# A change to a kernel

A Trainium2 kernel in Tile. Each change is traced through the code before it is run; then its result is given, and at the end why.

## The inputs

From the reference program:

~~~python
kernel_name = 'mk_adj_resnorm_d2_adj_256_572df4'
def setup_inputs(seed: int = 0):
    np.random.seed(seed)
    _w = jnp.asarray
    def _rec_inputs():
        import jax
        import jax.numpy as jnp
        _gk = jax.random.key(seed)
        x = -0.0002928 + 1 * jax.random.normal(jax.random.fold_in(_gk, 1), (16, 1024, 256), jnp.float32)
        _a = jax.random.bernoulli(jax.random.fold_in(_gk, 2), 0.015625, (1024, 1024))
        _a = jnp.logical_or(_a, jnp.swapaxes(_a, -1, -2))
        _a = jnp.logical_or(_a, jnp.eye(1024, dtype=bool))
        _af = _a.astype(jnp.float32)
        _af = _af * jax.random.uniform(jax.random.fold_in(_gk, 3), (1024, 1024), jnp.float32, 0.05, 5.06092)
        adj = _af
        return x, adj
    x, adj = _rec_inputs()
    def _L0_gnn_setup():
        import jax, jax.numpy as jnp
        import numpy as np
        HEADS = 4
        key = jax.random.key(seed)
        k1, k2, k3 = jax.random.split(key, 3)
        B, N, C = (16, 1024, 256)
        x = jax.random.normal(k1, (B, N, C), dtype=jnp.float32)
        para = jnp.ones((1, C, 32, 32), dtype=jnp.float32)
        adj = jax.random.normal(k2, (N, N), dtype=jnp.float32)
        kv_w = jax.random.normal(k3, (C, 2 * C), dtype=jnp.float32) * 0.02
        return {'x': x, 'para': para, 'adj': adj, 'kv_w': kv_w}
    _L0_gnn_all = _L0_gnn_setup()
    _L0_gnn_in = {k: v for k, v in _L0_gnn_all.items() if k in ('para', 'kv_w', )}
    del _L0_gnn_all
    def _L1_gnn_setup():
        import jax, jax.numpy as jnp
        import numpy as np
        N = 6890
        B = 32
        IN_DIM = 256
        HID_DIM = 128
        def _make_adj(key):
            a = jax.random.uniform(key, (N, N), dtype=jnp.float32)
            a = (a < 0.001).astype(jnp.float32)
            a = jnp.maximum(a, a.T)
            deg = jnp.sum(a, axis=1, keepdims=True)
            return a / jnp.maximum(deg, 1.0)
        def _graph_conv(x, adj, w_loop, w_neigh, b):
            loop = jnp.einsum('bnd,dh->bnh', x, w_loop)
            neigh = jnp.einsum('nm,bmh->bnh', adj, jnp.einsum('bnd,dh->bnh', x, w_neigh))
            return loop + neigh + b
        key = jax.random.key(seed)
        k = jax.random.split(key, 8)
        s1 = 1.0 / np.sqrt(IN_DIM)
        s2 = 1.0 / np.sqrt(HID_DIM)
        return {'x': jax.random.normal(k[0], (B, N, IN_DIM), dtype=jnp.float32), 'adj': _make_adj(k[1]), 'w1_loop': jax.random.normal(k[2], (IN_DIM, HID_DIM), dtype=jnp.float32) * s1, 'w1_neigh': jax.random.normal(k[3], (IN_DIM, HID_DIM), dtype=jnp.float32) * s1, 'b1': jnp.zeros((HID_DIM,), dtype=jnp.float32), 'w2_loop': jax.random.normal(k[4], (HID_DIM, IN_DIM), dtype=jnp.float32) * s2, 'w2_neigh': jax.random.normal(k[5], (HID_DIM, IN_DIM), dtype=jnp.float32) * s2, 'b2': jnp.zeros((IN_DIM,), dtype=jnp.float32)}
    _L1_gnn_all = _L1_gnn_setup()
    _L1_gnn_in = {k: v for k, v in _L1_gnn_all.items() if k in ('w1_loop', 'w1_neigh', 'b1', 'w2_loop', 'w2_neigh', 'b2', )}
    del _L1_gnn_all
    return {
        "x": x,
        "adj": adj,
        "L0_gnn_para": _L0_gnn_in["para"],
        "L0_gnn_kv_w": _L0_gnn_in["kv_w"],
        "L1_gnn_w1_loop": _L1_gnn_in["w1_loop"],
        "L1_gnn_w1_neigh": _L1_gnn_in["w1_neigh"],
        "L1_gnn_b1": _L1_gnn_in["b1"],
        "L1_gnn_w2_loop": _L1_gnn_in["w2_loop"],
        "L1_gnn_w2_neigh": _L1_gnn_in["w2_neigh"],
        "L1_gnn_b2": _L1_gnn_in["b2"],
    }
~~~

## The kernel

This version passes the check below. Parts that the changes do not touch are left out, as marked.

~~~python
import math
from contextlib import ExitStack
import concourse.bass as bass
import concourse.tile as tile
from concourse import mybir
from concourse.bass import ts
from concourse.masks import make_identity
from concourse._compat import with_exitstack
F32 = mybir.dt.float32
I32 = mybir.dt.int32
AF = mybir.ActivationFunctionType
ALU = mybir.AluOpType
# ... lines 13 to 28 left out
):
    nc = tc.nc
    B, N, C = x.shape
    P = 128
    NT = N // P
    NC = C // P
    HEADS = 4
    HD = C // HEADS
    HID = w1_loop.shape[1]
    FB = 512
    NJ = N // FB
# ... lines 40 to 45 left out
    ROWS = 31
    S = 32
    NB = N // S
    LIFT = 32.0
    UNITS = [(pair, j) for pair in range(NC) for j in range(NJ)]
    Q = P // S
    const = ctx.enter_context(tc.tile_pool(name="const", bufs=1))
    xpool = ctx.enter_context(tc.tile_pool(name="xpool", bufs=3))
    work = ctx.enter_context(tc.tile_pool(name="work", bufs=1))
    small = ctx.enter_context(tc.tile_pool(name="small", bufs=4))
    psum = ctx.enter_context(tc.tile_pool(name="psum", bufs=2, space=bass.MemoryType.PSUM))
    dram = ctx.enter_context(tc.tile_pool(name="dram", bufs=2, space=bass.MemoryType.DRAM))
    def big_psum(name):
        return psum.tile([P, N], F32, tag="big", name=name, bufs=3)
    def half_psum(name):
        return big_psum(name)[:, 0:FB]
    def bank_psum(name):
        return psum.tile([P, FB], F32, tag="bank", name=name, bufs=2)
    def load_x(b, name):
        xb = xpool.tile([P, NT, C], F32, tag="x", name=f"x_{name}")
        nc.sync.dma_start(out=xb, in_=x[b].rearrange("(t p) c -> p t c", p=P))
        return xb
    def row_tile(name):
        return work.tile([P, N], F32, tag="row", name=name, bufs=ROWS)
    def load_blocked(b, name):
        tiles = []
        for cc in range(NC):
            t = row_tile(f"xB_{name}_{cc}")
            for a in range(Q):
                c0 = cc * P + a * S
                nc.sync.dma_start(
                    out=t[a * S:(a + 1) * S, :].rearrange("k (bn r) -> k bn r", r=S),
                    in_=x[b, :, c0:c0 + S].rearrange("(bn k) r -> k bn r", k=S))
            tiles.append(t)
        return tiles
    x_first = xpool.tile([P, NT, C], F32, tag="x", name="x_0")
    kvw_sb = const.tile([P, NC, 2 * C], F32, name="kvw_sb")
# ... lines 83 to 85 left out
    for eng, cols in (nc.scalar, slice(0, C)), (nc.sync, slice(C, 2 * C)):
        eng.dma_start(out=kvw_sb[:, :, cols], in_=kv_w[:, cols].rearrange("(cc p) f -> p cc f", p=P))
    w1l_sb = const.tile([P, NC, HID], F32, name="w1l_sb")
    w1n_sb = const.tile([P, NC, HID], F32, name="w1n_sb")
    w2l_sb = const.tile([HID, C], F32, name="w2l_sb")
    w2n_sb = const.tile([HID, C], F32, name="w2n_sb")
    b1_sb = const.tile([HID, 1], F32, name="b1_sb")
    b2_sb = const.tile([P, C], F32, name="b2_sb")
    kv_sums = dram.tile([P, N], F32, tag="kv_sums", name="kv_sums", bufs=1)
    def sum_kv_weights():
        t = row_tile("kv_sums")
# ... lines 97 to 104 left out
    def load_weights():
# ... lines 106 to 110 left out
        nc.sync.dma_start(out=b2_sb, in_=b2.rearrange("(o f) -> o f", o=1).to_broadcast([P, C]))
# ... lines 112 to 115 left out
    ident = const.tile([P, P], F32, name="ident")
    make_identity(nc, ident)
    neg_half = const.tile([P, NB], F32, name="neg_half")
    nc.gpsimd.memset(neg_half, -0.5)
    ones_sb = const.tile([P, 1], F32, name="ones_sb")
    nc.gpsimd.memset(ones_sb, 1.0)
    fold = const.tile([P, Q, S], F32, name="fold")
# ... lines 123 to 128 stand in the diff
    far_adj = {n: dram.tile([2, P, N], F32, tag=f"adj_{n}", name=f"adjT_{n}", bufs=1)
               for n in (*QUARTERS.values(), 1, 2, 3, 4)}
    def fetch(n, name):
        rows = []
        for h in range(2):
            rows.append(row_tile(f"adj_{n}_{name}_{h}"))
            nc.sync.dma_start(out=rows[h], in_=far_adj[n][h])
        return rows
# ... lines 137 to 141 left out
    def fetch_quarters(name, ready=None):
        return {ij: (ready or {}).get(n) or fetch(n, name) for ij, n in QUARTERS.items()}
    def adj_block(i, j, k, quarters):
        return of_rows(quarters[i, j], k)
    def adj_sums(quarters, k):
        w11, w12, w21, w22 = (of_rows(quarters[ij], k) for ij in QUARTERS)
        t13, t24 = (row_tile(f"adjT_{n}_{k}") for n in (13, 24))
        t = {1: t13[:, 0:FB], 3: t13[:, FB:N], 2: t24[:, 0:FB], 4: t24[:, FB:N]}
# ... lines 150 to 155 left out
    def adj_blocked(mt):
        t = row_tile(f"adjB_{mt}")
        for a in range(Q):
            nc.sync.dma_start(
                out=t[a * S:(a + 1) * S, :].rearrange("k (bn r) -> k bn r", r=S),
                in_=adj[:, mt * P + a * S:mt * P + (a + 1) * S].rearrange("(bn k) r -> k bn r", k=S))
        return t
    def channel_major(blocked, name):
        dst = work.tile([P, NC, N], F32, tag="xT", name=name, bufs=2)
        for cc in range(NC):
            nc.vector.transpose(dst[:, cc, :], blocked[cc])
# ... lines 167 to 173 stand in the diff
                for cc in range(NC):
                    nc.tensor.transpose(pts[j][cc][:, ts(t - j * TJ, P)], xb[:, t, ts(cc, P)], ident)
            for cc in range(NC):
                (nc.vector.tensor_copy if cc else nc.scalar.copy)(xT[:, cc, ts(j, FB)], pts[j][cc])
# ... lines 178 to 184 stand in the diff
        for t in range(NT):
            nc.tensor.transpose(pc[:, ts(t, P)], c_col[:, t:t + 1].to_broadcast([P, P]), ident)
        c_row = work.tile([P, N], F32, tag="c_row", name="c_row_0")
        nc.scalar.copy(c_row, pc)
        return c_row
    def fold_sums(part, name, psum_tile=bank_psum):
        pm = psum_tile(f"{name}_ps")
        nc.tensor.matmul(pm[:, 0:NB], fold.rearrange("p a k -> p (a k)"), part[:, 0, :], start=True, stop=True)
# ... lines 193 to 210 stand in the diff
            nc.vector.bn_stats(st, xb[:, t, :])
            nc.vector.bn_aggr(mv[:, t, :], st)
    def reciprocal_deviation(mv, name, eps, count=NT):
        rstd = small.tile([P, NT], F32, tag="rstd", name=f"rstd_{name}", bufs=2)[:, 0:count]
        nc.vector.tensor_scalar_add(rstd, mv[:, :, 1], eps)
        nc.gpsimd.tensor_tensor(rstd, rstd, neg_half[:, 0:count], ALU.pow)
        return rstd
    def normalize(mv, rstd, xb, count=NT):
        for t in range(count):
            nc.vector.tensor_scalar(xb[:, t, :], xb[:, t, :], mv[:, t, 0:1], rstd[:, t:t + 1],
                                    op0=ALU.subtract, op1=ALU.mult)
    def layernorm(xb, name):
        mv = small.tile([P, NT, 2], F32, tag="mv", name=f"mv_{name}", bufs=2)
        statistics(mv, xb, range(NT), name)
        normalize(mv, reciprocal_deviation(mv, name, EPS), xb)
    def by_node(t):
        return t.rearrange("p (bn r) -> p bn r", r=S)
    class BlockedNorm:
        def __init__(self, xB, sums, name):
            self.xB, self.sums, self.name = xB, sums, name
        def mean(self):
            mean = small.tile([P, NB], F32, tag="mean", name=f"mean1_{self.name}", bufs=2)
            nc.vector.tensor_scalar_mul(mean, fold_sums(self.sums, f"sum1_{self.name}"), 1.0 / C)
            for cc in range(NC):
                x_cc = by_node(self.xB[cc])
                nc.vector.tensor_sub(x_cc, x_cc, mean.unsqueeze(2).to_broadcast([P, NB, S]))
        def squares(self):
            self.sq = [row_tile(f"sq_{self.name}_{cc}") for cc in range(NC)]
            for cc in range(NC):
                nc.scalar.activation(self.sq[cc], self.xB[cc], AF.Square)
        def sum_squares(self):
            self.part = small.tile([P, NC, NB], F32, tag="part", name=f"sq_part_{self.name}", bufs=2)
            for cc in range(NC):
                nc.vector.tensor_reduce(self.part[:, cc, :], by_node(self.sq[cc]), AX.X, ALU.add)
            join(self.part)
        def variance(self):
            self.rstd = small.tile([P, NB], F32, tag="rstd1", name=f"rstd1_{self.name}", bufs=2)
            nc.vector.tensor_scalar(self.rstd, fold_sums(self.part, f"sum2_{self.name}", half_psum), 1.0 / C, EPS,
                                    op0=ALU.mult, op1=ALU.add)
            nc.gpsimd.tensor_tensor(self.rstd, self.rstd, neg_half, ALU.pow)
        def scale(self):
            for cc in range(NC):
                x_cc = by_node(self.xB[cc])
                nc.vector.tensor_mul(x_cc, x_cc, self.rstd.unsqueeze(2).to_broadcast([P, NB, S]))
        def spread(self):
            self.x1T = channel_major(self.xB, f"x1T_{self.name}")
            self.nodes = nodes = dram.tile([N, C], F32, tag="x1d", name=f"x1d_{self.name}", bufs=3)
            for cc in range(NC):
                for a in range(Q):
                    c0 = cc * P + a * S
                    nc.sync.dma_start(out=nodes[:, c0:c0 + S].rearrange("(bn k) r -> k bn r", k=S),
                                      in_=by_node(self.xB[cc][a * S:(a + 1) * S, :]))
    def keys(b, xT, between=lambda: None):
        kT = work.tile([P, NC, N], F32, tag="kT", name=f"kT_{b}")
        for kb in range(NC):
            pk = big_psum(f"k_ps_{b}_{kb}")
            for j in range(NJ):
# ... lines 268 to 274 left out
    def value_group(b, v, xT, g, copy):
        per = FB // C
        pv = bank_psum(f"v_ps_{b}_{g}")
        for i in range(per):
            for cc in range(NC):
                nc.tensor.matmul(pv[:, ts(i, C)], xT[:, cc, ts(g * per + i, P)], kvw_sb[:, cc, C:2 * C],
                                 start=(cc == 0), stop=(cc == NC - 1))
        copy(v[:, g * per:(g + 1) * per, :], pv.rearrange("p (i c) -> p i c", c=C))
    def values(b, xT, copy=nc.scalar.copy, groups=NT * C // FB):
        v = work.tile([P, NT, C], F32, tag="v", name=f"v_{b}")
# ... lines 285 to 287 left out
    class KeysValues:
        def __init__(self, b, xT):
            self.b, self.xT = b, xT
        def sums(self):
            w11, w12, w21, w22 = (self.xT[:, cc, ts(j, FB)] for cc in range(NC) for j in range(NJ))
            t13, t24 = (row_tile(f"K_{self.b}_{k}") for k in range(2))
            t1, t3, t2, t4 = t13[:, 0:FB], t13[:, FB:N], t24[:, 0:FB], t24[:, FB:N]
# ... lines 295 to 299 left out
        def load(self):
            t = row_tile(f"kv_sums_{self.b}")
            nc.sync.dma_start(out=t, in_=kv_sums)
            self.a = []
            for k in range(2):
                a11, a21, a12, a22 = (kvw_sb[:, cc, ts(2 * k + kb, P)] for cc in range(NC) for kb in range(NC))
                s1, s2, s3, s4 = (t[:, ts(4 * k + n, P)] for n in range(4))
                self.a.append({1: a11, 2: a12, 3: s4, 4: a22, 5: s1, 6: s2, 7: s3})
        def key(self, n, dst, again=False):
            nc.tensor.matmul(dst, self.a[0][n], self.w[n], start=not again, stop=True, skip_group_check=again)
        def value(self, n, dst, again=False):
            for t in range(TJ):
                nc.tensor.matmul(dst[:, ts(t, P)], self.w[n][:, ts(t, P)], self.a[1][n],
                                 start=not again and t == 0, stop=True, skip_group_check=again or t > 0)
        def run(self, between=lambda: None, later=lambda: None):
            b = self.b
            kT = work.tile([P, NC, N], F32, tag="kT", name=f"kT_{b}")
            v = work.tile([P, NT, C], F32, tag="v", name=f"v_{b}")
            def copies(name):
                s12, s34 = (row_tile(f"{name}snap_{b}_{k}") for k in range(2))
                return s12[:, 0:FB], s12[:, FB:N], s34[:, 0:FB], s34[:, FB:N]
# ... lines 321 to 326 left out
            copy, add = nc.scalar.copy, nc.vector.tensor_add
# ... lines 328 to 334 left out
            add(kT[:, 0, 0:FB], p1, k_next)
            self.value(2, v_next)
            add(block(0, 0), tiles(y1), tiles(v_next))
# ... lines 338 to 352 left out
            add(kT[:, 1, FB:N], u3, p7)
            add(block(1, 1), tiles(z3), tiles(y7))
            self.key(3, k_first, again=True)
            copy(kT[:, 0, FB:N], k_first)
# ... lines 357 to 359 left out
            add(kT[:, 1, 0:FB], u1, k_next)
            self.value(4, v_next, again=True)
            add(block(1, 0), tiles(z1), tiles(v_next))
            return kT, v
    class Queries:
        def __init__(self, b, xb):
            self.b, self.xb = b, xb
            self.wg, self.adj = {}, {}
            self.pg = None
        def load(self, t):
            self.adj[t] = row_tile(f"adj_{self.b}_{t}")
            nc.sync.dma_start(out=self.adj[t], in_=adj[t * P:(t + 1) * P, :])
        def load_para(self):
            self.para = []
            for cb in range(NC):
                self.para.append(row_tile(f"para_{self.b}_{cb}"))
                nc.sync.dma_start(out=self.para[cb],
                                  in_=para[:, cb * P:(cb + 1) * P].rearrange("o p a b -> (o p) (a b)"))
        def weigh(self, t):
            self.likeness(t)
            self.times_adj(t)
# ... lines 381 to 387 stand in the diff
            nc.vector.scalar_tensor_tensor(wg, wg, 1.0, self.adj.pop(t), op0=ALU.add, op1=ALU.mult)
        def step(self, t):
            if t == 0:
                self.pg = [big_psum(f"g_ps_{self.b}_{cb}") for cb in range(NC)]
            wg = self.wg.pop(t)
            for cb in range(NC):
                for j in range(NJ):
                    nc.tensor.matmul(self.pg[cb][:, ts(j, FB)], self.xb[:, t, ts(cb, P)], wg[:, ts(j, FB)],
                                     start=(t == 0), stop=(t == NT - 1))
        def end(self):
            qT = work.tile([P, NC, N], F32, tag="qT", name=f"qT_{self.b}")
            for cb in range(NC):
                nc.vector.tensor_mul(qT[:, cb, :], self.pg[cb], self.para[cb])
                nc.scalar.activation(qT[:, cb, :], qT[:, cb, :], AF.Relu, scale=QSCALE)
            return qT
    class FastQueries(Queries):
        def __init__(self, b, xb):
            super().__init__(b, xb)
            self.T = {}
        def block(self, i, j):
            return self.xb[:, j * TJ:(j + 1) * TJ, ts(i, P)]
        def left(self, eng):
            s12, s34 = (row_tile(f"S_{self.b}_{k}").rearrange("p (s t c) -> p s t c", s=2, c=P) for k in range(2))
# ... lines 411 to 414 left out
            self.S = [s12[:, 0], s12[:, 1], s34[:, 0], s34[:, 1]]
        def right(self, k):
            lo, hi = self.wg[k], self.wg[TJ + k]
            h0, h1 = ts(0, FB), ts(1, FB)
            t12 = row_tile(f"T_{self.b}_{k}")
            if k % 2 == 0:
                self.t4 = row_tile(f"T4_{self.b}_{k}")
# ... lines 422 to 427 left out
        def pair(self, k):
# ... lines 429 to 431 left out
        def step(self, k, halfway=None, at=7):
# ... lines 433 to 437 left out
            lo, hi = self.wg.pop(k), self.wg.pop(TJ + k)
            t12, t4 = self.T.pop(k)
            h0, h1 = ts(0, FB), ts(1, FB)
            terms = {1: (self.block(0, 0), lo[:, h0]), 2: (self.block(0, 1), hi[:, h0]), 3: (self.S[3], hi[:, h1]),
                     4: (self.block(1, 1), t4), 5: (self.S[0], t12[:, h0]), 6: (self.S[1], t12[:, h1]),
                     7: (self.S[2], lo[:, h1])}
# ... lines 444 to 448 left out
        def end(self, between, aside):
            qT = work.tile([P, NC, N], F32, tag="qT", name=f"qT_{self.b}")
            u = row_tile(f"U_{self.b}")
            h0, h1 = ts(0, FB), ts(1, FB)
            p = self.p
            add = nc.vector.tensor_add
            p1 = row_tile(f"P1_{self.b}")[:, h0]
            nc.scalar.copy(p1, p[1])
            aside()
            add(u[:, h0], p1, p[6])
            add(qT[:, 0, h0], p1, p[2])
            add(u[:, h1], u[:, h0], p[7])
            add(qT[:, 1, h0], u[:, h1], p[4])
            between()
            add(qT[:, 1, h1], u[:, h1], p[5])
            add(u[:, h0], u[:, h0], p[5])
            add(qT[:, 0, h1], u[:, h0], p[3])
            self.qT = qT
            return qT
        def scale(self):
            for cb in range(NC):
                nc.vector.tensor_mul(self.qT[:, cb, :], self.qT[:, cb, :], self.para[cb])
                nc.scalar.activation(self.qT[:, cb, :], self.qT[:, cb, :], AF.Relu, scale=QSCALE)
    class Attention:
        def __init__(self, b, xB, qT, kT, v):
            self.b, self.xB, self.qT, self.kT, self.v = b, xB, qT, kT, v
# ... lines 475 to 481 stand in the diff
                name = f"s_{b}_{u}_{mt}"
                split = first is not None and (first + mt) % 4 == 2
                if split:
                    halves = [bank_psum(f"{name}_{s}") for s in range(2)]
                else:
                    ps = big_psum(name)
                    halves = [ps[:, ts(s, FB)] for s in range(2)]
                for s in range(2):
                    rows = slice(s * HD, (s + 1) * HD)
                    nc.tensor.matmul(halves[s], self.kT[rows, pair, ts(mt, P)], self.qT[rows, pair, ts(j, FB)],
                                     start=True, stop=True)
                pr = row_tile(f"pr_{b}_{u}_{mt}")
                if split:
                    for s in range(2):
                        nc.scalar.activation(pr[:, ts(s, FB)], halves[s], AF.Exp)
# ... lines 497 to 516 stand in the diff
            prs = self.pr.pop(u)
            for mt in range(NT):
                for s in range(2):
                    nc.tensor.matmul(pav[s * HD:(s + 1) * HD, :],
                                     self.v[:, mt, pair * P + s * HD:pair * P + (s + 1) * HD],
                                     prs[mt][:, ts(s, FB)], start=(mt == 0), stop=(mt == NT - 1))
            self.o[u] = pav
            if turned:
                self.turn(u)
        def turn(self, u):
            name, pav = f"o_{self.b}_{u}", self.o[u]
            self.o[u] = work.tile([P, FB], F32, tag="o", name=name) if u % 2 else row_tile(name)[:, 0:FB]
            nc.vector.transpose(self.o[u], pav)
        def add(self, *units):
            b, half = self.b, FB // S
            u0, n = units[0], len(units)
            pd = bank_psum(f"den_ps_{b}_{u0}")
            den = pd[:, 0:2 * half * n]
            part = [self.parts.pop(u) for u in units][0]
            nc.tensor.matmul(den, fold.rearrange("p a k -> p (a k)"),
                             part[:, u0 % 2:u0 % 2 + n, :].rearrange("p u k -> p (u k)"), start=True, stop=True)
            den = den.rearrange("p (u s h) -> p u s h", u=n, s=2)
            rden = self.rden[:, u0 * half:(u0 + n) * half].rearrange("p (u h) -> p u h", u=n)
            for s in range(2):
                rows = slice(s * HD, (s + 1) * HD)
                nc.vector.reciprocal(rden[rows], den[rows, :, s, :])
            for k, u in enumerate(units):
                pair, j = UNITS[u]
                o = by_node(self.o.pop(u))
                nc.vector.tensor_mul(o, o, rden[:, k, :].unsqueeze(2).to_broadcast([P, half, S]))
                dst = by_node(self.xB[pair][:, ts(j, FB)])
                nc.vector.tensor_add(dst, dst, o)
                nc.vector.tensor_reduce(self.sums[:, pair, ts(j, half)], dst, AX.X, ALU.add)
            if u == len(UNITS) - 1:
                join(self.sums)
        def watch(self):
# ... lines 553 to 555 left out
    def safe_attention(b, xb, qT, kT, v):
        for pair in range(NC):
            for j in range(NJ):
                pav = bank_psum(f"zav_{b}_{pair}_{j}")
                den = small.tile([P, TJ, 2], F32, tag="den", name=f"zden_{b}_{pair}_{j}", bufs=2)
                for s in range(2):
                    rows = slice(s * HD, (s + 1) * HD)
                    probs = []
                    for i in range(TJ):
                        t = j * TJ + i
                        ps = big_psum(f"zs_{b}_{pair}_{t}_{s}")
                        for mj in range(NJ):
                            nc.tensor.matmul(ps[:, ts(mj, FB)], qT[rows, pair, ts(t, P)],
                                             kT[rows, pair, ts(mj, FB)], start=True, stop=True)
                        nmax = small.tile([P, 1], F32, tag="nmax", name=f"znmax_{b}_{pair}_{t}_{s}")
                        nc.vector.tensor_reduce(nmax, ps, AX.X, ALU.max, negate=True)
                        pr = row_tile(f"zpr_{b}_{pair}_{t}_{s}")
                        nc.scalar.activation(pr, ps, AF.Exp, bias=nmax, accum_out=den[:, i, s:s + 1])
                        probs.append(pr)
                    for mt in range(NT):
                        pt = big_psum(f"zpT_ps_{b}_{pair}_{j}_{s}_{mt}")
                        for i in range(TJ):
                            nc.tensor.transpose(pt[:, ts(i, P)], probs[i][:, ts(mt, P)], ident)
                        pT = work.tile([P, FB], F32, tag="row", name=f"zpT_{b}_{pair}_{j}_{s}_{mt}", bufs=ROWS)
                        nc.vector.tensor_copy(pT, pt[:, 0:FB])
                        nc.tensor.matmul(pav[rows, :], v[:, mt, pair * P + s * HD:pair * P + (s + 1) * HD], pT,
                                         start=(mt == 0), stop=(mt == NT - 1))
                oT = row_tile(f"zoT_{b}_{pair}_{j}")[:, 0:FB]
                nc.scalar.copy(oT, pav)
                rden = small.tile([P, TJ, 2], F32, tag="zrden", name=f"zrden_{b}_{pair}_{j}", bufs=2)
                nc.vector.reciprocal(rden, den)
                po = bank_psum(f"zo_ps_{b}_{pair}_{j}")
                for i in range(TJ):
                    nc.tensor.transpose(po[:, ts(i, P)], oT[:, ts(i, P)], ident)
                for i in range(TJ):
                    t = j * TJ + i
                    for s in range(2):
                        cols = slice(pair * P + s * HD, pair * P + (s + 1) * HD)
                        nc.vector.scalar_tensor_tensor(
                            xb[:, t, cols], po[:, i * P + s * HD:i * P + (s + 1) * HD], rden[:, i, s:s + 1],
                            xb[:, t, cols], op0=ALU.mult, op1=ALU.add)
    def blocked_of(xb, name):
        tiles = []
        for cc in range(NC):
            t = row_tile(f"x1B_{name}_{cc}")
            dst = t.rearrange("p (t i r) -> p t i r", i=Q, r=S)
            for i in range(Q):
                for a in range(Q):
                    c0 = cc * P + a * S
                    nc.sync.dma_start(out=dst[a * S:(a + 1) * S, :, i, :], in_=xb[i * S:(i + 1) * S, :, c0:c0 + S])
            tiles.append(t)
        return tiles
    class GraphConv:
        def __init__(self, b, xT, nodes=None, x=None):
            self.b, self.xT, self.nodes, self.x = b, xT, nodes, x
        def load_x(self):
            self.x = xpool.tile([P, NT, C], F32, tag="x", name=f"x1_{self.b}")
            nc.sync.dma_start(out=self.x, in_=self.nodes.rearrange("(t p) c -> p t c", p=P))
        def inner(self):
# ... lines 615 to 620 left out
            self.t1 = row_tile(f"t1_{b}").rearrange("p (t f) -> p t f", f=HID)
# ... lines 622 to 626 left out
        def relu(self, j, src):
            if j == 0:
                self.h1T = row_tile(f"h1T_{self.b}")
            nc.scalar.activation(self.h1T[:, ts(j, FB)], src, AF.Relu, bias=b1_sb, scale=1.0 / LIFT)
        def first(self, quarters, between=None):
            for j in range(NJ):
                ph = half_psum(f"h1_ps_{self.b}_{j}")
                self.loop(ph, j, start=True)
                for mt in range(NT):
                    if (j, mt) == (0, TJ) and between:
                        between()
                    nc.tensor.matmul(ph, self.t1[:, mt, :], adj_block(mt // TJ, j, mt % TJ, quarters),
                                     start=False, stop=(mt == NT - 1))
                self.relu(j, ph)
        def turn_blocks(self):
            h1B = row_tile(f"h1B_{self.b}")
            nc.vector.transpose(h1B, self.h1T)
            self.h1d = dram.tile([N, HID], F32, tag="h1d", name=f"h1d_{self.b}", bufs=2)
# ... lines 645 to 651 left out
        def turn(self, j):
            if j == 0:
                self.h1 = row_tile(f"h1_{self.b}")
            pt = half_psum(f"h1n_ps_{self.b}_{j}")
            for i in range(TJ):
                nc.tensor.transpose(pt[:, ts(i, P)], self.h1T[:, ts(j * TJ + i, P)], ident)
            nc.scalar.copy(self.h1[:, ts(j, FB)], pt)
# ... lines 659 to 697 left out
        def finish_aside(self, dst):
            shift = small.tile([P, NT], F32, tag="shift", name=f"shift_{self.b}", bufs=1)
            nc.vector.scalar_tensor_tensor(shift, self.mv[:, :, 0], -1.0, self.rstd, op0=ALU.mult, op1=ALU.mult)
            for t in range(NT):
                nc.scalar.activation(self.x[:, t, :], self.x[:, t, :], AF.Identity, bias=shift[:, t:t + 1],
                                     scale=self.rstd[:, t:t + 1])
            nc.sync.dma_start(out=dst.rearrange("(t p) c -> p t c", p=P), in_=self.x)
        def ending(self, dst, quarters, aside):
            per = FB // C
            parts, banks = [], {}
            def leave(g, mv, rstd, aside=True):
                rows = self.x[:, g * per:(g + 1) * per, :]
                if aside:
# ... lines 711 to 713 left out
                    for i in range(per):
                        nc.scalar.activation(rows[:, i, :], rows[:, i, :], AF.Identity, bias=shift[:, i:i + 1],
                                             scale=rstd[:, i:i + 1])
# ... lines 717 to 742 left out
    class Joined:
        def __init__(self, c1, c2):
            self.c1, self.c2, self.b = c1, c2, c1.b
            self.far = {}
        def fetch(self, *names):
            for n in names:
                self.far[n] = fetch(n, self.b)
        def left(self, eng):
            t1 = [self.c1.t1[:, j * TJ:(j + 1) * TJ, :] for j in range(2)]
            h1 = [self.c2.h1[:, ts(j, FB)].rearrange("p (t f) -> p t f", f=HID) for j in range(2)]
            s12, s34 = (row_tile(f"R_{self.b}_{k}").rearrange("p (s t f) -> p s t f", s=2, f=HID) for k in range(2))
# ... lines 754 to 758 left out
        def product(self, n, dst, start=False, again=False):
            rows = self.far[{1: "00", 2: "10", 3: "11", 4: 4, 5: 1, 6: 2, 7: 3}[n]]
            for k in range(TJ):
                nc.tensor.matmul(dst, self.x[n][:, k, :], of_rows(rows, k),
                                 start=(start and k == 0), stop=(k == TJ - 1), skip_group_check=again)
        def run(self, between=None):
            c1, c2, b = self.c1, self.c2, self.b
            between = between or {}
            def turn_to(n):
                for f in between.get(n, ()):
                    f()
            first, third, second = (half_psum(f"hu_ps_{b}_{i}") for i in range(3))
            s12, s34 = (row_tile(f"snap_{b}_{k}") for k in range(2))
            p1, u1, u3, p7 = s12[:, 0:FB], s12[:, FB:N], s34[:, 0:FB], s34[:, FB:N]
            c1.loop(third, 0, start=True)
            self.product(1, first, start=True)
            nc.scalar.copy(p1, first)
            turn_to(1)
            self.product(2, third)
            nc.vector.tensor_add(p1, p1, third)
            turn_to(2)
            self.product(6, first, again=True)
            nc.scalar.copy(u1, first)
            c1.relu(0, p1)
            turn_to(6)
            self.product(7, second, start=True)
            nc.scalar.copy(p7, second)
            turn_to(7)
            self.product(5, first, again=True)
            nc.scalar.copy(u3, first)
            turn_to(5)
            self.product(4, second, again=True)
            c2.uT = row_tile(f"uT_{c2.b}")
            nc.vector.tensor_add(c2.uT[:, 0:FB], u1, second)
            nc.gpsimd.tensor_add(c2.uT[:, FB:N], u3, p7)
            turn_to(4)
            c1.loop(first, 1, again=True)
            self.product(3, first, again=True)
            c1.relu(1, first)
            turn_to(3)
    def run():
        idle = bank_psum("idle")
        for _ in range(16):
            nc.tensor.transpose(idle[:, 0:P], ident, ident)
        xT, c_col = prepare_first(x_first)
# ... lines 804 to 809 left out
        tiles = {mt: adj_blocked(mt) for mt in (0, TJ, 1)}
        load_weights()
        def first_weights():
            q.c_row, q.c_col = first_row(c_col), c_col
# ... lines 814 to 820 left out
        xb = load_x(1, "1")
        quarters = {ij: [] for ij in QUARTERS}
        def turn_adj(mts):
            for mt in mts:
                i, k = mt // TJ, mt % TJ
                src = tiles.pop(mt)
                for j in range(NJ):
                    if k % 2 == 0:
                        quarters[i, j].append(row_tile(f"adjT_{i}{j}_{k // 2}"))
# ... lines 830 to 844 left out
        for b in range(B):
            more = b + 1 < B
            att = Attention(b, xB, qT, kT, v)
            c1, c2, c3 = (convs.get(b - k) for k in (1, 2, 3))
            both = Joined(c1, c2) if c2 else None
            if c1 and more:
                xb, blocked = coming
            if c2:
                c2.load_h1()
            if more:
                q = (FastQueries if c1 else Queries)(b + 1, xb)
            def load_next():
                nonlocal coming
                if b + 2 < B:
                    coming = load_x(b + 2, str(b + 2)), load_blocked(b + 2, str(b + 2))
# ... lines 860 to 863 left out
            def two_units(pair, before_first=lambda: None, before_second=lambda: None):
                u = NJ * pair
                att.outputs(u, half_psum, turned=False)
                before_first()
                att.turn(u)
                att.outputs(u + 1, turned=False)
                before_second()
                att.turn(u + 1)
            if more and not c1:
                for u in range(len(UNITS)):
                    att.scores(u)
                    if u:
                        att.add(u - 1)
                    att.outputs(u)
                    if u == 2:
                        for t in range(3):
# ... lines 880 to 891 stand in the diff
                att.add(0)
                att.outputs(1)
                for t in (0, TJ):
                    q.load(t)
                c1.inner()
                q.left(nc.gpsimd)
# ... lines 898 to 901 left out
                c1.first(quarters, lambda: (att.add(1), adj_sums(quarters, 1), adj_sums(quarters, 2), weigh_first()))
                c1.turn_blocks()
                att.scores(2)
                att.outputs(2)
# ... lines 906 to 909 left out
                att.scores(3)
                for t in (2, TJ + 2, 3, TJ + 3):
                    q.load(t)
                for t in (2, TJ + 2, 3, TJ + 3):
                    q.likeness(t)
                q.right(1)
# ... lines 916 to 934 stand in the diff
                          2: (lambda: att.add(0, 1),),
                          6: (lambda: q.likeness(0), lambda: c3 and c3.moments()),
                          7: (lambda: q.likeness(TJ),),
                          5: (weigh_first,),
                          4: (lambda: c3 and c3.finish(out[b - 3]),)})
                c2.last()
                c1.turn_blocks()
                att.both_scores(1)
# ... lines 943 to 946 left out
                    q.likeness(t)
                def weigh_second():
                    q.times_adj(1)
                    q.times_adj(TJ + 1)
                    q.right(1)
                two_units(1, before_second=weigh_second)
# ... lines 953 to 961 stand in the diff
                for t in range(3, NT):
                    q.load(t)
                for t in range(3, NT):
                    q.likeness(t)
                tiles[2] = adj_blocked(2)
                q.times_adj(3)
# ... lines 968 to 970 left out
                att.add(3)
                att.watch()
                for mt in (3, 5, 6, 7):
                    tiles[mt] = adj_blocked(mt)
# ... lines 975 to 978 left out
                norm.mean()
# ... lines 980 to 982 left out
                norm.squares()
                norm.sum_squares()
# ... lines 985 to 988 left out
                norm.variance()
# ... lines 990 to 993 left out
                kT, v = kv.run(later=lambda: (norm.scale(), norm.spread(), turn_adj((2, 3))))
                turn_adj((5, 6, 7))
            elif more:
                q.pair(2)
                q.step(0)
                q.step(1, lambda: att.add(*((2, 3) if both else (3,))), 5)
                q.pair(3)
                q.step(2, norm.mean)
# ... lines 1002 to 1004 left out
                qT = q.end(norm.sum_squares, norm.squares)
                xB = load_blocked(b + 1, f"a{b + 1}")
                load_next()
                kT, v = kv.run(norm.variance, q.scale)
                att.watch()
                if not c2:
                    adj_sums(quarters, 3)
                norm.scale()
                norm.spread()
            else:
                c2.load_x()
                both.fetch("00", "10", 2, 3)
# ... lines 1017 to 1024 stand in the diff
            convs[b] = GraphConv(b, norm.x1T, norm.nodes)
        c1, c2, c3, c4 = (convs[B - k] for k in (1, 2, 3, 4))
        both = Joined(c1, c2)
        both.fetch("00", "10", 2, 3, 1, 4, "11")
        quarters = fetch_quarters("e", both.far)
        c2.load_x()
        c1.inner()
        both.left(nc.vector)
# ... lines 1033 to 1035 left out
        both.run({2: (c3.moments,), 7: (lambda: c3.finish(out[B - 3]),), 4: (lambda: c1.turn(0),)})
        c2.last()
        c1.turn(1)
        c2.moments()
        c1.ending(out[B - 1], quarters, lambda: c2.finish_aside(out[B - 2]))
    with tc.manual_schedule():
        run()
    good = small.tile([P, 2], F32, tag="good", name="good", bufs=1)
    ext = small.tile([P, 2], F32, tag="ext", name="ext", bufs=1)
# ... lines 1045 to 1049 left out
    pn = bank_psum("good_ps")
    nc.tensor.matmul(pn[0:1, 0:1], good[:, 0:1], ones_sb, start=True, stop=True)
    n_good = small.tile([1, 1], I32, tag="n_good", name="n_good", bufs=1)
    nc.vector.tensor_copy(n_good, pn[0:1, 0:1])
    count = nc.values_load(n_good[0:1, 0:1])
    with tc.If(count < P):
        with tc.For_i(0, B, 1) as b:
# ... lines 1057 to 1063 stand in the diff
                q.weigh(t)
                q.step(t)
            q.load_para()
            safe_attention("z", xb, q.end(), kT, v)
            layernorm(xb, "za")
            conv = GraphConv("z", channel_major(blocked_of(xb, "z"), "x1T_z"), x=xb)
            quarters = fetch_quarters("z")
            conv.inner()
            conv.first(quarters)
            for j in range(NJ):
                conv.turn(j)
# ... lines 1075 to 1081 left out
def kernel(**inputs):
# ... lines 1083 to 1089 left out
    for name in _INS:
        a = _np.ascontiguousarray(inputs[name])
        arrays[f"in_{name}_dram"] = a
        args.append(nc.dram_tensor(f"in_{name}_dram", a.shape, _mybir.dt.from_np(a.dtype), kind="ExternalInput").ap())
    for i, (shape, dtype) in enumerate(_OUTS):
        dt = _mybir.dt.from_np(_np.dtype(dtype))
        args.append(nc.dram_tensor(f"out_{i}_dram", shape, dt, kind="ExternalOutput").ap())
# ... lines 1097 to 1101 left out
~~~

## The check

Each version is built for the chip and then run in the instruction-level simulator with its race detector on. The run must end, and the outputs must be finite and agree with the reference within bounds. A version can fail by a data race, a semaphore race, a deadlock, NaN or inf, wrong values, a read of memory that it has not written, or a refusal by the build. The simulator fills memory that was never written with NaN and refuses most reads of bytes that still belong to an earlier tile. Tile gives a tile its slot at its first write; tiles of one tag take their slots in the order in which the code first writes them, while other ready work may be reordered; a deadlock over slots is found when the kernel is built.

## Change 1, to the kernel above

~~~diff
--- before.py
+++ after.py
@@ -123,6 +123,10 @@
     nc.vector.tensor_reduce(fold[:, 0, :], ident.rearrange("p (i k) -> p k i", k=S), AX.X, ALU.add)
     for a in range(1, Q):
         nc.vector.tensor_copy(fold[:, a, :], fold[:, 0, :])
+    c_sums = const.tile([P, S + NT], F32, name="c_sums")
+    nc.gpsimd.memset(c_sums, 0.0)
+    squares = [c_sums[:, 0:S], c_sums[:, NT:NT + S]]
+    taken = []
     rden_min = const.tile([P, B], F32, name="rden_min")
     rden_max = const.tile([P, B], F32, name="rden_max")
     QUARTERS = {(0, 0): "00", (0, 1): "01", (1, 0): "10", (1, 1): "11"}
@@ -167,7 +171,7 @@
         return dst
     def prepare_first(xb):
         xT = work.tile([P, NC, N], F32, tag="xT", name="xT_0", bufs=2)
-        c_col = small.tile([P, NT], F32, tag="c_col", name="c_col_0", bufs=2)
+        c_col = small.tile([P, NT], F32, tag="c_col", name="c_col_0", bufs=1)
         pts = [[half_psum(f"xT_ps_0_{cc}") for cc in range(NC)], [bank_psum(f"xT_ps_1_{cc}") for cc in range(NC)]]
         for j in range(NJ):
             for t in range(j * TJ, (j + 1) * TJ):
@@ -178,7 +182,6 @@
         for j in range(NJ):
             rows = slice(j * TJ, (j + 1) * TJ)
             nc.vector.tensor_reduce(c_col[:, rows], xb[:, rows, :], AX.X, ALU.add)
-        nc.vector.tensor_scalar_mul(c_col, c_col, 1.0 / C)
         return xT, c_col
     def first_row(c_col):
         pc = big_psum("mean_ps")
@@ -193,18 +196,29 @@
         return pm[:, 0:NB]
     def join(part):
         nc.vector.tensor_add(part[:, 0, :], part[:, 0, :], part[:, 1, :])
-    def means(q, xb, name):
-        c_col = small.tile([P, NT], F32, tag="c_col", name=f"c_col_{name}", bufs=2)
-        for t in range(NT):
-            nc.scalar.activation(xb[:, t, :], xb[:, t, :], AF.Identity, accum_out=c_col[:, t:t + 1])
-        nc.gpsimd.tensor_scalar_mul(c_col, c_col, 1.0 / C)
-        line = dram.tile([1, N], F32, tag="line", name=f"line_{name}")
-        nc.sync.dma_start(out=line.rearrange("o (t p) -> p (o t)", p=P), in_=c_col)
-        q.c_col = c_col
-        def row():
-            q.c_row = work.tile([P, N], F32, tag="c_row", name=f"c_row_{name}")
-            nc.sync.dma_start(out=q.c_row, in_=line.to_broadcast([P, N]))
-        return row
+    class NodeSums:
+        def __init__(self, q, xb, name):
+            self.q, self.name = q, name
+            self.square = squares[len(taken) % 2]
+            taken.append(name)
+            q.c_col = self.square[:, 0:NT]
+            for t in range(NT):
+                nc.scalar.activation(xb[:, t, :], xb[:, t, :], AF.Identity, accum_out=self.square[:, t:t + 1])
+        def turn(self):
+            self.turned = small.tile([P, S], F32, tag="mean", name=f"c_turned_{self.name}", bufs=2)
+            nc.vector.transpose(self.turned, self.square)
+        def line(self):
+            self.nodes = dram.tile([1, N], F32, tag="line", name=f"line_{self.name}")
+            dst = self.nodes.rearrange("o (t a r) -> a (o t) r", a=Q, r=S)
+            for a in range(Q):
+                nc.sync.dma_start(out=dst[a], in_=self.turned[a * S:a * S + NT, :])
+        def row(self):
+            self.q.c_row = work.tile([P, N], F32, tag="c_row", name=f"c_row_{self.name}")
+            nc.sync.dma_start(out=self.q.c_row, in_=self.nodes.to_broadcast([P, N]))
+        def all(self):
+            self.turn()
+            self.line()
+            self.row()
     def statistics(mv, xb, ts_, name):
         for t in ts_:
             st = small.tile([P, nc.vector.BN_STATS_DIM], F32, tag="st", name=f"st_{name}_{t}")
@@ -381,7 +395,7 @@
         def likeness(self, t):
             wg = row_tile(f"wg_{self.b}_{t}")
             nc.scalar.activation(wg, self.c_row, AF.Abs, bias=self.c_col[:, t:t + 1], scale=-1.0)
-            nc.scalar.activation(wg, wg, AF.Tanh, scale=-0.5)
+            nc.scalar.activation(wg, wg, AF.Tanh, scale=-0.5 / C)
             self.wg[t] = wg
         def times_adj(self, t):
             wg = self.wg[t]
@@ -475,7 +489,7 @@
             self.parts, self.o, self.pr = {}, {}, {}
             self.rden = small.tile([P, len(UNITS) * FB // S], F32, tag="rden", name=f"rden_{b}", bufs=2)
             self.sums = small.tile([P, NC, NB], F32, tag="sums", name=f"sums_{b}", bufs=2)
-        def scores(self, u, first=None):
+        def scores(self, u, first=None, summed=True):
             b, (pair, j) = self.b, UNITS[u]
             self.pr[u] = prs = []
             for mt in range(NT):
@@ -497,20 +511,29 @@
                 else:
                     nc.scalar.activation(pr, ps, AF.Exp)
                 prs.append(pr)
+                if summed:
+                    self.collect(u, mt)
+            if summed:
+                self.partial(u)
+        def collect(self, u, *mts):
+            prs = self.pr[u]
+            for mt in mts:
                 if mt == 1:
-                    acc = row_tile(f"acc_{b}_{u}")
-                    nc.vector.tensor_add(acc, prs[0], pr)
+                    self.acc = row_tile(f"acc_{self.b}_{u}")
+                    nc.vector.tensor_add(self.acc, prs[0], prs[1])
                 elif mt > 1:
-                    nc.vector.tensor_add(acc, acc, pr)
+                    nc.vector.tensor_add(self.acc, self.acc, prs[mt])
+        def partial(self, u):
+            b = self.b
             accB = row_tile(f"accB_{b}_{u}")
-            nc.vector.transpose(accB, acc)
+            nc.vector.transpose(accB, self.acc)
             if u % 2 == 0:
                 self.part = small.tile([P, 2, N // S], F32, tag="den_part", name=f"den_part_{b}_{u}", bufs=2)
             nc.vector.tensor_reduce(self.part[:, u % 2, :], by_node(accB), AX.X, ALU.add)
             self.parts[u] = self.part
-        def both_scores(self, pair):
+        def both_scores(self, pair, summed=True):
             for j in range(NJ):
-                self.scores(NJ * pair + j, j * NT)
+                self.scores(NJ * pair + j, j * NT, summed or j == 0)
         def outputs(self, u, psum_tile=bank_psum, turned=True):
             b, (pair, j) = self.b, UNITS[u]
             pav = psum_tile(f"av_{b}_{u}")
@@ -880,12 +903,11 @@
                             q.load(t)
                             q.weigh(t)
                     if u == 0:
-                        means(q, xb, str(b + 1))()
+                        NodeSums(q, xb, str(b + 1)).all()
             elif more and not both:
                 att.scores(0)
                 att.outputs(0)
-                row = means(q, xb, str(b + 1))
-                row()
+                NodeSums(q, xb, str(b + 1)).all()
                 kv = KeysValues(b + 1, channel_major(blocked, f"xT_{b + 1}"))
                 att.scores(1)
                 kv.sums()
@@ -916,19 +938,26 @@
                 att.add(2)
                 att.outputs(3)
             elif more:
-                att.both_scores(0)
-                row = means(q, xb, str(b + 1))
+                att.both_scores(0, summed=False)
+                nodes = NodeSums(q, xb, str(b + 1))
+                att.collect(1, 1, 2, 3)
+                nodes.turn()
+                att.collect(1, *range(4, NT))
+                att.partial(1)
                 both.fetch("00", "10")
                 c2.load_x()
-                row()
                 def next_xT():
                     ready["xT"] = channel_major(blocked, f"xT_{b + 1}")
                 two_units(0, before_second=next_xT)
                 kv = KeysValues(b + 1, ready["xT"])
                 kv.sums()
+                both.fetch(2, 3)
+                nodes.line()
+                both.fetch(1)
+                nodes.row()
                 for t in (0, TJ):
                     q.load(t)
-                both.fetch(2, 3, 1, 4, "11")
+                both.fetch(4, "11")
                 c1.inner()
                 both.left(nc.gpsimd)
                 both.run({1: (lambda: q.left(nc.gpsimd),),
@@ -953,9 +982,8 @@
             else:
                 att.both_scores(0)
                 two_units(0)
-                att.add(0, 1)
                 att.both_scores(1)
-                two_units(1)
+                two_units(1, before_second=lambda: att.add(0, 1))
             norm = BlockedNorm(xB, att.sums, str(b))
             if more and not c1:
                 kv = KeysValues(b + 1, ready["xT"])
@@ -1017,8 +1045,8 @@
                 c1.inner()
                 both.left(nc.gpsimd)
                 both.fetch(1, 4, "11")
-                both.run({1: (lambda: att.add(2, 3), att.watch), 2: (norm.mean, norm.squares, norm.sum_squares), 7: (norm.variance,),
-                          5: (norm.scale, norm.spread)})
+                both.run({1: (lambda: att.add(2, 3), att.watch), 6: (norm.mean, norm.squares, norm.sum_squares),
+                          5: (norm.variance,), 4: (norm.scale, norm.spread)})
                 c1.turn(0)
                 c2.last()
                 c1.turn(1)
@@ -1057,7 +1085,7 @@
             xb = load_x(b, "z")
             xT = channel_major(load_blocked(b, "z"), "xT_z")
             q = Queries("z", xb)
-            means(q, xb, "z")()
+            NodeSums(q, xb, "z").all()
             kT, v = keys("z", xT), values("z", xT)
             for t in range(NT):
                 q.load(t)
~~~

### Trace

1. The hunks, in order.
   - Setup adds const tile `c_sums` [128, 40], a GpSimd memset, two views (columns 0:32 and 8:40) and the list `taken`.
   - `c_col` goes to `bufs=1`, and its `1.0 / C` multiply goes.
   - `means` becomes `NodeSums`, with `turned` under small tag `mean` and a line in DRAM.
   - `likeness` scales Tanh by `-0.5 / C`.
   - `scores` is split into `collect` and `partial`.
   - The early branches and the z loop call `.all()`.
   - The steady branch defers unit 1's sums and moves line, row and fetches.
   - The last iteration moves `att.add(0, 1)` into `two_units(1, ...)` and moves norm stages in `both.run` to 6, 5 and 4.

2. Space. In bytes per partition, rounded to 32 per tile: rows 31*4096 = 126976, xT 16384, c_row 4096, kT+v+qT 24576, o 2048, x 24576, together 198656. Printed const tiles before: 4096 + 4*1024 + 32 + 1024 + 512 + 128 + 32 + 512 + 64 + 64 = 10560. Printed small tiles before: c_col 64, st 128, mv 128, rstd 64, mean 256, part 512, rstd1 256, den_part 512, rden 512, sums 512, den 64, nmax 128, zrden 64, shift 32, good/ext/n_good 96, together 3328. The sum is 212544. The change adds 160 and removes 32, giving 212672 against about 212,800, since the Trainium skill's SBUF page leaves about 208 KiB usable. The printed tiles fit with about 150 bytes left. Unprinted tags in `ending` or `watch` could matter; those lines are left out.

3. Is every byte that the transpose reads written? `nc.vector.transpose(self.turned, self.square)` reads 32 columns, while ACT writes only 8. Square 0 reads 0:32 and square 1 reads 8:40; `nc.gpsimd.memset(c_sums, 0.0)` covers all 40. Every source column is therefore finite.

4. Does the overlap of the squares corrupt sums? Name "1" writes columns 0:8, "2" writes 8:16, "3" writes 0:8, "15" writes 0:8, and "z" writes 8:16. Square 0's transpose also reads 8:16, but those land in rows a*32+8 to a*32+15 of `turned`, which `a * S:a * S + NT` never sends. Square 1's column t sits at local column t, so its rows are 0 to 7 as well. The read of 8:16 and the later write of it hit the same tile, and Tile records that WAR. A reused column is not added to either: the removed `means` gave `accum_out` a fresh, unset tile, so the write replaces.

5. Index check of the line. Blockwise, turned[32a+t, r] = square[32a+r, t], the sum of node 128t+32a+r. `dst` is `"o (t a r) -> a (o t) r"`, so dst[a] is [8, 32] at address 128t+32a+r, and the source is [8, 32] starting at partition 32a. For a=3, t=7, r=31 both name node 1023. Row 0 of `line` is fully written by four DMAs before `row` broadcasts it through the tracked DRAM tile.

6. Scale. `c_col` and `c_row` both hold sums now, in `first_row` (transposes of `c_col`) and in `NodeSums`. |row - col| is C times the former value, and `scale=-0.5 / C` restores the tanh argument. The z queries pass through the same `likeness`. No printed line uses either as a mean elsewhere.

7. Tag `mean`, two slots: turned_{b+1} is written before mean1_b in each trip. The readers of `turned` are the line DMAs, issued before `norm.mean()`. Each next writer needs a tile two places back, already read. No cycle arises. `c_col` with one slot has one tile, `c_col_0`.

8. Split scores, steady branch. `both_scores(0, summed=False)` passes `summed or j == 0`: unit 0 True, unit 1 False. Unit 0 runs collect mt 0 (nothing), mt 1 (new acc), 2 to 7, then partial, which makes `self.part`. Unit 1 runs collect 1, 2, 3, then `nodes.turn()`, collect 4 to 7, partial(1) into column 1 of the same part. `outputs` pops `self.pr` only afterwards in `two_units(0...)`. All eight terms are added once, and `self.acc` is not replaced before its transpose.

9. Row slots there. acc_1 is now first written after pr_7 rather than after pr_1. Within the scores the peak, 16 probability rows plus acc and accB, occurs at accB_1 in both versions. Afterwards fetches 2, 3 and 1 come before `q.load`, and 4 and "11" after. The live set after "11" is the old one, and no reader between them releases a row. The line DMA stands behind fetches 2 and 3 on the Sync queue; those wait for earlier units' reads, none of which needs `c_row`. `likeness(0)` at stage 6 comes after `row`, so `q.c_row` exists. The order is satisfiable.

10. Last iteration. Could `o`, with one slot, block? turn(1) fills it. `two_units(1)` runs outputs(2), turn(2) into a row, outputs(3), then `before_second` = add(0, 1), which reads o_1, then turn(3). The release is written before the next fill. In PSUM, av_3 holds one `bank` and den_ps_0 takes the other, since the score halves were already consumed by Exp. `den_part` has two tiles live for two slots. The extra o_0 row rides alongside 16 probabilities, two xB rows and few others, well under 31.

11. Stages in `both.run`. add(2, 3) with `join(self.sums)` is at 1; mean, squares, sum_squares at 6; variance at 5; scale, spread at 4. The keys run in order 1, 2, 6, 7, 5, 4, 3, so the dependencies hold. variance takes a `big` slot as the fourth after third, first and second; `third` was released by `tensor_add(p1, p1, third)`. The two sq rows come after the far rows of products 1, 2 and 6 are last read, so pressure is lower than at stage 2. spread at 4 precedes `c1.loop(first, 1, again=True)`, as it did at 5, so the xT slot position against that reader is unchanged. `norm.x1T` is set before `convs[b]`.

12. Weighing. Operands are legal: an fp32 SBUF transpose, DMAs starting at partitions 0, 32, 64, 96, and ACT bias columns from SBUF. The riskiest new access is the 32-column transpose over an 8-column sum, closed by the memset. The remaining doubt is the thin space margin with left-out small tiles. The forecast is a pass.

Verdict before the run: it passes the check (chance of passing: 85 in 100).

### Result

The version passed the check. It also gave the right result on a Trainium2 chip.

## Why change 1 passed

A near version deadlocked:

~~~text
DeadlockException: Deadlock detected!
Tile o_15_3_11894 (needed by I-11895, InstStreamTranspose from kernel.py::552) is waiting for a slot of tag 'o' of pool 'work' (bufs=1); all of that tag's slots are held by o_15_1_11745.
Tile den_ps_15_2_11973 (needed by I-11974, InstMatmult from kernel.py::559) is waiting for a slot of tag 'bank' of pool 'psum' (bufs=2); all of that tag's slots are held by av_15_3_11877, den_ps_15_0_11896.
If the tiles on a line above must be live at the same time, raise bufs= for their tag or give some of them another tag.
  line 1126, in kernel: with _tile.TileContext(nc) as tc:
~~~

From that version to this one:

~~~diff
--- before.py
+++ after.py
@@ -984,6 +984,5 @@
                 two_units(0)
                 att.both_scores(1)
-                two_units(1)
-                att.add(0, 1)
+                two_units(1, before_second=lambda: att.add(0, 1))
             norm = BlockedNorm(xB, att.sums, str(b))
             if more and not c1:
~~~

The riskiest move is in the last trip's `else` branch, where the old kernel ran `att.add(0, 1)` before `both_scores(1)`. Tag `o` comes from pool `work` with `bufs=1`, and `turn` writes it for odd units. `turn(1)` leaves o_1 there; only `add(0, 1)` pops and reads it, and `turn(3)` needs the same slot.

The new call is `two_units(1, before_second=lambda: att.add(0, 1))`. `two_units` runs `before_second()` between `outputs(u + 1, turned=False)` and `att.turn(u + 1)`, so o_1's last read is written ahead of the transpose that refills its slot.

The near version wrote `two_units(1)` and then `att.add(0, 1)`. Its message names the cycle. o_15_3, needed by the InstStreamTranspose I-11895, waits for the slot held by o_15_1. The reads that free it come later in the code, behind that transpose on VectorE, since `run()` stands in `tc.manual_schedule()`, where each engine keeps the written order.

The second line follows from the first. den_ps_15_2 finds both `bank` slots held: av_15_3 is read by the stuck transpose, and den_ps_15_0 by the `reciprocal` in `add(0, 1)`. Under `tc.manual_schedule()`, one slot whose reads and next first write are on the same engine must be read out, in written order, before that write; here that comes from the code's `bufs=1`, its `with tc.manual_schedule():` around `run()` and the message.

The trace in hindsight. Step 10 decided it: "The release is written before the next fill" is the very line on which the near version differs, and its `bank` count (av_3 plus den_ps_0) matches the holders in the message. Step 12 instead ranked the 32-column transpose as the riskiest access; `c_sums` is wholly memset, so that close also stands.

Step 7 is false in "in each trip": trip 15 has no `more`, so it runs no `NodeSums` and writes only mean1_15. The tag still does not block.

Step 2's sums recount to 212672 of about 212,800, but left-out tiles kept the margin open; the pass settles that the space suffices. Step 9's row claims rested partly on left-out `kv.sums` lines; the build found no deadlock there. The result on the chip was right as well.

To carry over. When a consumer under `tc.manual_schedule()` is moved closer to the next producer of a one-slot tag, check that its last read is still written before that tag's next first write, and check which PSUM slots the moved block and its blocked neighbour hold.
